# Bidirectional Mamba block followed by a routed mixture-of-experts layer

A Trainium2 kernel in raw Bass, and a series of changes to it. Each change is traced through the code, then its result is given.

The kernel runs 16 units (8 batches, two scan directions each) of 16 scan steps, and every engine walks the same step counter `m` with its own share of the work. PE projects inputs through the PSUM banks `F` and `M`, spreads `du` into slots 2 and 4 of `in_b`, sums states in `Y`, and accumulates each batch's output in `F`. The scalar engine computes decays, normalizations and copies out of PSUM, the vector engine and Pool do products, scans and gating, and SP moves data. The first norms, router logits, sort and expert tiles are threaded into the same loop. Counting semaphores such as `pe_du`, `dve_scan`, `act_xn` and `out_xn` order the engines, and helper functions such as `front_step`, `ln_step` and `out_step` fix at which step each piece is issued.

## The inputs

The reference program's inputs, by name, type and shape:

~~~text
L0_attn_x: float32 [8, 512, 128]
L0_attn_ln_g: float32 [128]
L0_attn_ln_b: float32 [128]
L0_attn_combine_w: float32 [128, 256]
L0_attn_combine_b: float32 [128]
L0_attn_f_in_w: float32 [512, 128]
L0_attn_f_conv_w: float32 [256, 4]
L0_attn_f_conv_b: float32 [256]
L0_attn_f_x_w: float32 [40, 256]
L0_attn_f_dt_w: float32 [256, 8]
L0_attn_f_dt_b: float32 [256]
L0_attn_f_A_log: float32 [256, 16]
L0_attn_f_D: float32 [256]
L0_attn_f_out_w: float32 [128, 256]
L0_attn_b_in_w: float32 [512, 128]
L0_attn_b_conv_w: float32 [256, 4]
L0_attn_b_conv_b: float32 [256]
L0_attn_b_x_w: float32 [40, 256]
L0_attn_b_dt_w: float32 [256, 8]
L0_attn_b_dt_b: float32 [256]
L0_attn_b_A_log: float32 [256, 16]
L0_attn_b_D: float32 [256]
L0_attn_b_out_w: float32 [128, 256]
L0_ffn_router_w: float32 [8, 128]
L0_ffn_gate_w: float32 [8, 352, 128]
L0_ffn_up_w: float32 [8, 352, 128]
L0_ffn_down_w: float32 [8, 128, 352]
~~~

## The kernel

This version passes the check below. Parts that the changes do not touch are left out, as marked.

~~~python
import concourse.bass as bass
from concourse import mybir
from contextlib import ExitStack
F32 = mybir.dt.float32
I32 = mybir.dt.int32
U32 = mybir.dt.uint32
ALU = mybir.AluOpType
ACT = mybir.ActivationFunctionType
AX_X = mybir.AxisListType.X
P = 128
NB, L, H = 8, 512, 128
KB = L // P
NBLK = NB * KB
DI, DS, DR, NTAP = 256, 16, 8, 4
NDBC = DR + 2 * DS
G, DD = 4, 32
R = DS // G
J = DI // DD
RH = 2
NSTEP = J * R // RH
UNITS = 2 * NB
E, IF, IFP = 8, 352, 384
NCH = IFP // P
NTILE = NBLK + E - 1
EPS = 1e-5
LAST = UNITS * NSTEP
NP, NR = 3, 5
NA, NH = 4, 13
LEAD = 2
LATE = 2
CLEAR = 3
WARM, WARM_PAUSE = 16, 4
GATHER_ORDER = (0, 1, 2, 3, 6, 4, 5, 7)
NW, ND = 2, 2
SILU_SET, EXP_SET = "silu_and_others", "natural_log_exp_and_others"
GATE_ON_DVE = (3, 4, 5, 2 * UNITS - 1)
C_ON_DVE = (41, 56, 180, 217, 226, LAST - 1)
C_ID, C_TRI, C_SEL, C_IOTA, C_THR, C_NOTFIRST, C_TILE = 0, 128, 256, 288, 296, 328, 584
C_SPREAD = C_TILE + NTILE
C_END = C_SPREAD + 4 * P
NCOL = 14
def front_step(v, even, odd):
    return NSTEP * v + (odd if v % 2 and v > 1 else even)
def fronts(m, even, odd):
    return [v for v in range(1, UNITS) if front_step(v, even, odd) == m]
def turns(m, k):
    return [b for b in range(1, NB) if NSTEP * 2 * b + k == m]
def ln_step(c, part):
    return (0, 3, 6, 9, 13, 15, 18, 21)[c] + (-3, 0, 2, 3, 3, 4, 5)[part]
def norms(m, part):
    return [c for c in range(NB) if ln_step(c, part) == m]
R0 = ln_step(NB - 1, 6) + 1
F0 = R0 + 29
G0 = F0 + 7 * NTILE // 2 + 14
def tiles_at(m, k, more=0):
    return [n for n in range(NTILE + more) if F0 + 7 * n // 2 + k == m]
def gates_at(m, k):
    return [n for n in tiles_at(m, k) if n % 2 or n == NTILE - 1]
def gather_step(b):
    return G0 + 4 * GATHER_ORDER.index(b)
def gathers(m, k):
    return [b for b in range(NB) if gather_step(b) + k == m]
def out_step(b, k):
    s0 = NSTEP * (2 * b + 1)
    if b < NB - 1:
        return s0 + NSTEP + (12, 12, 12, 12, 10, 13, 13, 12)[k]
    return s0 + (8, 9, 17, 21, 4, 22, 25, 17)[k]
STEPS = max(LAST + 6, out_step(NB - 1, 6) + 1, gather_step(NB - 1) + 10)
def place(s):
    return s // 4, s % 2, (s // 2) % 2
def c_on_pool(m):
    return m + 1 - sum(x <= m for x in C_ON_DVE)
def gates_on_dve(i):
    return sum(x <= i for x in GATE_ON_DVE)
def gates_on_pool(i):
    return i + 1 - gates_on_dve(i)
def c_on_dve(m):
    return sum(x <= m for x in C_ON_DVE)
def mamba_moe_kernel(nc, x, in_wT, conv_wT, x_wT, dt_wT, A_log, out_w, comb_wT, comb_b,
                     col_vectors, router_wT, gate_up, down, consts, out):
    ctx = ExitStack()
    with ctx:
        def sb(name, shape, dt=F32):
            return ctx.enter_context(nc.sbuf_tensor(name, shape, dt))
        def sem(name):
            return ctx.enter_context(nc.semaphore(name))
        def sems(name, n):
            return [sem(f"{name}{i}") for i in range(n)]
        def dram(name, shape, dt=F32):
            return nc.dram_tensor(name, shape, dt, kind="Internal").ap()
# ... lines 91 to 94 left out
        dbc_d = dram("dbc_scratch", (2, NDBC, L))
        def by_batch(t, b):
            return t.rearrange("(b k p) h -> b p k h", b=NB, p=P)[b]
        cst = sb("cst", [P, C_END])
        ones = sb("ones", [P, P])
        w_in = sb("w_in", [P, 2, NTAP + 1, DI])
        w_x = sb("w_x", [P, 2, 2, NDBC])
        w_dt = sb("w_dt", [DR, 2, DI])
        diag_D = sb("diag_D", [P, 4, P])
        w_out = sb("w_out", [P, 2, 2, H])
        cols = sb("cols", [P, 16])
        A_sb = sb("A_sb", [P, 2, J, R])
        rw = sb("rw", [P, E])
        comb_bias = sb("comb_bias", [1, H])
        xn = sb("xn", [P, KB, H])
        xn2 = sb("xn2", [P, KB, H])
        stats = sb("stats", [P, (NB - 1) * KB, 6])
        moments = sb("moments", [P, NB, KB, 2])
        rstd = sb("rstd", [P, NB, 2, KB])
        shift = sb("shift", [P, NB, 2, KB])
        xnT = sb("xnT", [P, L])
        xpad = sb("xpad", [P, L + 6])
        xi = sb("xi", [P, 2, 2, L])
        tmpA = sb("tmpA", [P, 2, L])
# ... lines 119 to 130 left out
        gu_w = sb("gu_w", [P, NW, 2, IFP])
        dn_w = sb("dn_w", [P, ND, NCH, H])
        xs = sb("xs", [P, 2, H])
        xsT = sb("xsT", [P, 2, P])
        th_f = sb("th_f", [P, 3, IFP])
        up_f = sb("up_f", [P, 2, IFP])
        ys = sb("ys", [P, 2, H])
        attn_in = sb("attn_in", [P, 2, KB, H])
        xin = attn_in
        late_in = (xn[:, :, :], attn_in[:, 0, :, :])
        logits = sb("logits", [P, NBLK, E])
        pos_u = sb("pos_u", [P, NBLK], U32)
        ej_i = sb("ej_i", [P, NTILE], I32)
        small = sb("small", [P, 64])
        def bank(name):
            return ctx.enter_context(nc.psum_tensor(name, [P, 512], F32))
        Y, F, M = bank("y"), bank("front"), bank("moe")
        in_b = ctx.enter_context(nc.psum_tensor("in_b", [P, R + 1, L], F32))
        ident = cst[:, C_ID:C_ID + P]
        tri = cst[:, C_TRI:C_TRI + P]
        sel = cst[:, C_SEL:C_SEL + DD]
        def spread(j):
            return cst[:, C_SPREAD + j % 4 * P:C_SPREAD + (j % 4 + 1) * P]
# ... lines 154 to 159 left out
        def conv_bias(d, h):
            return cols[:, 2 * d + h:2 * d + h + 1]
        def dt_bias(d, h):
            return cols[:, 4 + 2 * d + h:5 + 2 * d + h]
        def rows_of(b):
            return gu_w[:, b % 2, :, :].rearrange("p a c -> p (a c)")[:, 0:KB * H].rearrange("p (k h) -> p k h", h=H)
        def scratch(i, n=NBLK * E):
            return gu_w[:, i // 3, :, :].rearrange("p a b -> p (a b)")[:, (i % 3) * 256:(i % 3) * 256 + n]
        in_front, in_back, in_w, in_out, in_all_x = sem("in_front"), sem("in_back"), sem("in_w"), sem("in_out"), sem("in_all_x")
        in_x = sems("in_x", 2)
        out_xn = sem("out_xn")
        in_again = sem("in_again")
        out_dbc = sem("out_dbc")
        in_half, in_bc = sems("in_half", 2), sems("in_bc", 2)
        in_pair = sems("in_pair", NP)
        in_base, out_attn = sem("in_base"), sem("out_attn")
        out_clear = sem("out_clear")
        in_sort, out_sort = sems("in_sort", 2), sems("out_sort", 2)
        in_xs = sems("in_xs", 2)
        in_expert, in_down = sems("in_expert", NW), sems("in_down", ND)
# ... lines 180 to 206 left out
        N_ONE, N_POS, N_TILE_EXPERT = 5, 19, 21
        def wait_delta(e, v, h):
            if v == 0 and h == 0:
                e.wait_ge(dve_delta, 1)
            else:
                e.wait_ge(pool_delta, 2 * v + h)
        def wait_du(e, v, h):
            if v == 0 and h == 0:
                e.wait_ge(dve_du, 1)
            else:
                e.wait_ge(pool_du, 2 * v + h)
        def wait_gated(e, i):
            if i in GATE_ON_DVE:
                e.wait_ge(dve_gated, gates_on_dve(i))
            else:
                e.wait_ge(pool_gated, gates_on_pool(i))
        def wait_bc(e, v):
            if v == 0:
                for h in range(2):
                    e.wait_ge(in_half[h], 16)
            e.wait_ge(in_bc[v % 2], 32 * (v // 2 + 1) - (16 if v % 2 == 0 else 0))
        def du_slot(v, h):
            return 1 + v % 2 if h else 0
        def wait_c(e, m):
            e.wait_ge(pool_C, c_on_pool(m))
            if c_on_dve(m):
                e.wait_ge(dve_C, c_on_dve(m))
        def wait_pair(e, q):
            if q == 0:
                e.wait_ge(act_first, 2)
            else:
                e.wait_ge(in_pair[q % NP], 32 * ((q - 1) // NP + 1 if q % NP else q // NP))
        def sync_program(e):
            e.dma_start(xin[:, 0, :, :], by_batch(x, 0)).then_inc(in_x[0], 16)
            n = NTAP * DI
            flat_cwb = cwb.rearrange("p d k c -> p (d k c)")
            e.dma_start(ident, consts[:, C_ID:C_ID + P]).then_inc(in_front, 16)
            e.dma_start(inw_t[:, 0, :], in_wT[:, 0, :]).then_inc(in_front, 16)
            e.dma_start(flat_cwb[:, 0:n], conv_wT[0:n].unsqueeze(0).broadcast_to([P, n])).then_inc(in_front, 16)
            e.dma_start(cols[:, 0:NCOL], col_vectors).then_inc(in_front, 16)
            e.dma_start(w_x[:, :, :, :], x_wT).then_inc(in_w, 16)
            e.dma_start(w_dt[:, :, :], dt_wT).then_inc(in_w, 16)
            e.dma_start(A_sb[:, :, :, :], A_log).then_inc(in_w, 16)
            e.dma_start(x_rest, x[KB * P:, :].rearrange("(n p) h -> p n h", p=P)).then_inc(in_all_x, 16)
            e.dma_start(cst[:, P:], consts[:, P:]).then_inc(in_back, 16)
            e.dma_start(outw_t, out_w).then_inc(in_out, 16)
            e.dma_start(combw_t, comb_wT).then_inc(in_out, 16)
            e.dma_start(rw[:, :], router_wT).then_inc(in_out, 16)
            e.dma_start(comb_bias[:, :], comb_b).then_inc(in_out, 16)
            e.dma_start(inw_t[:, 1, :], in_wT[:, 1, :]).then_inc(in_back, 16)
            e.dma_start(flat_cwb[:, n:], conv_wT[n:].unsqueeze(0).broadcast_to([P, n])).then_inc(in_back, 16)
            def store_norm(c):
                e.wait_ge(act_xn, c + 1)
                e.dma_start(by_batch(xn_d, c), xn[:, :, :]).then_inc(out_xn, 16)
            def load_again(b):
                e.wait_ge(pe_x_turned, b)
                e.dma_start(xn2[:, :, :], by_batch(x, b)).then_inc(in_again, 16)
            def store_dbc(v):
                e.wait_ge(act_dbc, v + 1)
                if v >= 2:
                    wait_bc(e, v - 2)
                e.dma_start(dbc_d[v % 2], dbc).then_inc(out_dbc, 16)
            def load_bc(v):
# ... lines 270 to 273 left out
                if v >= 2:
                    e.wait_ge(dve_mult, NSTEP * (v - 1))
                    wait_c(e, NSTEP * (v - 1) - 1)
                if v == 0:
                    for h in range(2):
# ... lines 279 to 282 left out
                for dst, row in ((B_rep, DR), (C_rep, DR + DS))[0 if v else 1:]:
                    e.dma_start(dst[:, k, :, :].rearrange("p r t -> p (r t)"),
                                dbc_d[k, row:row + DS, :].rearrange("(g r) t -> g (r t)", g=G)
                                .unsqueeze(0).broadcast_to([DD, G, R * L])).then_inc(in_bc[k], 16)
            def load_pair(v, p):
                q = 4 * v + p
                wait_delta(e, v, p // 2)
                for j in range(2):
# ... lines 291 to 293 left out
                    e.dma_start(delta_rep[:, (2 * q + j) % NR, :], tmpA[c:c + DD, p // 2, :]
                                .unsqueeze(1).broadcast_to([DD, G, L])).then_inc(in_pair[q % NP], 16)
            store_dbc(0)
            load_bc(0)
# ... lines 298 to 300 left out
            def clear_sorted(n):
                w = min(KB, NTILE - n)
                if n == 0:
                    e.wait_ge(pool_zero, 1)
                e.dma_start(flat[:, n:n + w, :],
                            up_f[:, :, :].rearrange("p a c -> p (a c)")[:, 0:w * H].rearrange(
                                "p (n h) -> p n h", h=H)).then_inc(out_clear, 16)
            for m in range(STEPS):
                u, s = divmod(m, NSTEP)
                for c in norms(m, 0):
                    if c >= 1:
                        if c >= 2:
                            e.wait_ge(act_xn, c - 1)
                        if c == 2:
                            e.wait_ge(act_xn2, 1)
                        e.dma_start(xin[:, c % 2, :, :], by_batch(x, c)).then_inc(in_x[c % 2], 16)
                if CLEAR <= m and KB * (m - CLEAR) < NTILE:
                    clear_sorted(KB * (m - CLEAR))
# ... lines 319 to 334 left out
                for b in range(NB):
                    if NSTEP * (2 * b + 1) + (NSTEP - 2 if b < NB - 1 else -2) == m:
                        if b >= 1:
                            e.wait_ge(pe_base, b)
                        e.dma_start(x_in[:, :, :], by_batch(x, b)).then_inc(in_base, 16)
                for b in range(NB):
                    if out_step(b, 6) == m:
                        e.wait_ge(act_out, b + 1)
                        dst = out if b >= NB - LATE else attn_d
                        e.dma_start(by_batch(dst, b), xnT[:, :].rearrange("p (k h) -> p k h", k=KB)).then_inc(out_attn, 16)
                for c in range(NB):
                    if R0 + 5 + 20 * c // 8 == m:
                        e.wait_ge(out_xn, 16 * (c + 1))
                        if c >= 2:
                            e.wait_ge(out_sort[c % 2], 64 * (c // 2))
                        e.wait_ge(act_xn, NB)
                        e.dma_start(attn_in[:, c % 2, :, :], by_batch(xn_d, c)).then_inc(in_sort[c % 2], 16)
                for n in tiles_at(m, 0):
                    if n == 0:
                        e.wait_ge(out_sort[0], 256)
                        e.wait_ge(out_sort[1], 256)
                        e.wait_ge(dve_route, N_TILE_EXPERT)
# ... lines 357 to 374 left out
                for b in gathers(m, 5):
                    if b < NB - LATE:
                        e.wait_ge(act_fin, b + 1)
                        e.dma_start(by_batch(out, b), attn_in[:, b % 2, :, :]).then_inc(out_fin[b % 2], 16)
                for b in gathers(m, 0):
                    if b < NB - LATE:
# ... lines 381 to 383 left out
                        else:
                            e.wait_ge(out_sort[b % 2], 256)
                        e.dma_start(attn_in[:, b % 2, :, :], by_batch(attn_d, b)).then_inc(in_attn[b % 2], 16)
            e.wait_ge(out_attn, 16 * NB)
            for k in range(2):
                e.wait_ge(out_fin[k], 16 * (NB - LATE) // 2)
        def tensor_program(e):
            def turn_xn(c):
                e.wait_ge(act_xn, c + 1)
                if c == 0:
                    e.wait_ge(act_z, 2)
                else:
                    e.wait_ge(act_logits, c)
                for k in range(KB):
                    i = e.transpose(M[:, k * P:(k + 1) * P], xn[:, k, :], ident)
                i.then_inc(pe_xn_turned, 1)
            def router(c):
                e.wait_ge(act_xnT, c + 1)
                for k in range(KB):
                    i = e.matmul(M[:, k * E:(k + 1) * E], xnT[:, k * P:(k + 1) * P], rw[:, :], start=True, stop=True)
                i.then_inc(pe_logits, 1)
            def turn_x(b):
                e.wait_ge(act_xn2, b + 1)
                if b == 0:
                    e.wait_ge(dve_xn2, 1)
                    e.wait_ge(in_front, 64)
                else:
                    e.wait_ge(act_z, 2 * (2 * b - 1) + 2)
                    if b >= 2:
                        e.wait_ge(act_out, b - 1)
                for k in range(KB):
                    i = e.transpose(F[:, k * P:(k + 1) * P], xn2[:, k, :], ident)
                i.then_inc(pe_x_turned, 1)
            def in_proj(v, h, part):
                b, d = divmod(v, 2)
                if part:
                    pass
                elif h and not v:
                    e.wait_ge(dve_win, 2)
                elif h:
                    e.wait_ge(act_xin, 2 * v - 1)
                elif d == 0 and h == 0:
                    e.wait_ge(act_xpad, b + 1)
                    if v == 0:
                        e.wait_ge(dve_win, 1)
                elif v:
                    if v == 1:
                        e.wait_ge(pool_win, 2)
                    e.wait_ge(act_z, 2 * (v - 1) + 2)
                for k in range(2 * part, 2 * part + 2):
                    at = k if d == 0 else 2 * (NTAP - 1) - k
                    i = e.matmul((M if v == 0 and h else F)[:, :], w_in[:, d, k, h * P:(h + 1) * P], xpad[:, at:at + L],
                                 start=(k == 0), stop=(k == NTAP - 1))
                if part:
                    i.then_inc(pe_in, 1)
# ... lines 439 to 449 left out
            def x_proj(v):
                d = v % 2
                if v == 0:
                    e.wait_ge(in_w, 48)
                for h in range(2):
                    e.wait_ge(act_xi, 2 * v + h + 1)
                    i = e.matmul(F[0:NDBC, :], w_x[:, d, h, :], xi[:, v % 2, h, :], start=(h == 0), stop=(h == 1))
                i.then_inc(pe_dbc, 1)
            def dt_proj(v, h):
                d = v % 2
                if h and v:
                    e.wait_ge(act_dt, 2 * v + 1)
                else:
                    e.wait_ge(act_dbc, v + 1)
                e.matmul((M if v == 0 and h else F)[:, :], w_dt[:, d, h * P:(h + 1) * P], dbc[0:DR, :], start=True, stop=True).then_inc(pe_dt, 1)
            def spread_du(v, j):
                wait_du(e, v, j // 4)
                if J * v + j >= 2:
                    e.wait_ge(dve_scan, 2 * (J * v + j - 1))
                e.matmul(in_b[:, 2 + 2 * (j % 2), :], spread(j), du[:, du_slot(v, j // 4), :],
                         start=True, stop=True).then_inc(pe_du, 1)
            def first_pair(j):
                e.wait_ge(in_back, 48)
                wait_delta(e, 0, 0)
                e.wait_ge(act_dt, j + 1)
                e.matmul((F, M)[j][:, :], spread(j), tmpA[:, 0, :], start=True, stop=True).then_inc(pe_first, 1)
            def first_skip():
                e.wait_ge(dve_diag, 1)
                e.wait_ge(dve_wout, 1)
                e.matmul(Y[:, :], diag_D[:, 0, :], xi[:, 0, 0, :], start=True, stop=False,
                         skip_group_check=True).then_inc(pe_skip, 1)
# ... lines 481 to 490 left out
            def sum_states(u, h, rh, groups=(0, 1, 2, 3), signal=True):
                m = NSTEP * u + 8 * h
                wait_c(e, m + 2 * groups[-1] + rh)
                for r in range(RH):
                    for c in groups:
                        i = e.matmul(Y[c * DD:(c + 1) * DD, :], sel, hs[:, (m + 2 * c + rh) % NH, r * L:(r + 1) * L],
                                     start=False, stop=(rh == 1 and r == RH - 1), skip_group_check=True)
                if signal:
                    i.then_inc(pe_y, 1)
# ... lines 500 to 509 left out
            def residual_mm(b):
                e.wait_ge(act_base, b + 1)
                e.matmul(F[:, :], ident, x_in[:, :, :].rearrange("p k h -> p (k h)"),
                         start=False, stop=False, skip_group_check=True).then_inc(pe_base, 1)
            def experts_mm(b):
                e.wait_ge(in_late[b - (NB - LATE)], 64)
                e.matmul(F[:, :], ident, late_in[b - (NB - LATE)].rearrange("p k h -> p (k h)"),
                         start=False, stop=False, skip_group_check=True).then_inc(pe_late, 1)
            def final_mm(b):
                if b:
# ... lines 520 to 526 left out
                e.matmul(M[:, :], ident, rows_of(b).rearrange("p k h -> p (k h)"),
                         start=False, stop=True).then_inc(pe_fin, 1)
            def out_mm(b, q):
                wait_gated(e, 4 * b + q)
                for k in range(KB):
                    i = e.matmul(F[:, k * H:(k + 1) * H], yg[:, q // 2, q % 2, k * P:(k + 1) * P],
                                 w_out[:, q // 2, q % 2, :], start=False, stop=(q == 3), skip_group_check=True)
                i.then_inc(pe_out, 1)
# ... lines 535 to 547 left out
                for h in range(2):
                    i = e.matmul(Y[:, (2 * d + h) * H:(2 * d + h + 1) * H], outw_t[:, d, h * P:(h + 1) * P],
                                 combw_t[:, d, :], start=True, stop=True)
            i.then_inc(pe_wout, 1)
            for _ in range(WARM_PAUSE):
                e.matmul(in_b[:, 0, 0:P], ones[:, :], ones[:, :], start=True, stop=True)
            first_pair(0)
            spread_du(0, 0)
            first_pair(1)
            first_skip()
            for m in range(STEPS):
                u, s = divmod(m, NSTEP)
                for i in range(1, 2 * UNITS):
                    if 8 * i + 8 == m:
                        skip(i)
                if m == 0:
                    z_proj(0, 0)
                    z_proj(0, 1)
                for v in fronts(m, -16, -16):
                    if v > 1:
                        in_proj(v, 0, 0)
                for v in fronts(m, -15, -15):
                    if v == 1:
                        in_proj(v, 0, 0)
                    in_proj(v, 0, 1)
                for v in fronts(m, -14, -14):
                    in_proj(v, 1, 0)
                for v in fronts(m, -13, -13):
                    in_proj(v, 1, 1)
                if m >= 12 and m - 12 < LAST - 8 and (m - 12) % 8 == 0:
                    u2, s2 = divmod(m - 12, NSTEP)
                    sum_states(u2, s2 // 8, 0)
                for v in fronts(m, -10, -11):
                    x_proj(v)
                for b in turns(m, -18):
                    turn_x(b)
                if m % 2 and m + 1 < LAST:
                    v, k = divmod(m + 1, NSTEP)
                    spread_du(v, k // 2)
                for n in tiles_at(m, 8):
                    w = n % NW
                    e.wait_ge(act_xsT, n + 1)
                    if n:
                        e.wait_ge(act_up, n)
                    if n >= 3:
                        e.wait_ge(act_ys, n - 2)
                    e.wait_ge(in_expert[w], 16 * (n // NW + 1))
                    for c in range(NCH):
                        i = e.matmul(M[:, c * P:(c + 1) * P], gu_w[:, w, 0, c * P:(c + 1) * P], xsT[:, n % 2, :],
                                     start=True, stop=True)
                    i.then_inc(pe_gate, 1)
                    if n + 1 < NTILE:
                        e.wait_ge(in_xs[(n + 1) % 2], 16 * ((n + 1) // 2 + 1))
                        e.transpose(M[:, IFP:IFP + P], xs[:, (n + 1) % 2, :], ident).then_inc(pe_xs, 1)
                for c in norms(m, 4):
                    turn_xn(c)
# ... lines 604 to 636 left out
                    z_proj(v, 1)
                for b in range(NB):
                    if b >= NB - LATE and out_step(b, 7) == m:
                        experts_mm(b)
                    for q in range(4):
                        if out_step(b, q) == m:
                            out_mm(b, q)
                for v in fronts(m, -10, -11):
                    dt_proj(v, 0)
                for v in fronts(m, -9, -10):
                    dt_proj(v, 1)
                for c in norms(m, 5):
                    router(c)
                if m == R0 + 3:
                    e.wait_ge(dve_route, N_ONE)
                    e.matmul(M[:, 0:256], tri, scratch(0), start=True, stop=True)
                    e.matmul(M[:, 256:512], ones[:, :], scratch(0), start=True, stop=True).then_inc(pe_route, 1)
                if m == F0 + 5:
                    e.wait_ge(dve_route, N_TILE_EXPERT)
                    e.wait_ge(in_xs[0], 16)
                    e.transpose(M[:, IFP:IFP + P], xs[:, 0, :], ident).then_inc(pe_xs, 1)
                for rh in range(RH):
                    if m == LAST + 0 + rh:
# ... lines 660 to 664 left out
        def scalar_program(e):
            def inverse_root(first, n):
                e.wait_ge(dve_norm, 4 * min(first, 1) + 4)
                r = rstd[:, first:first + n, :, :].rearrange("p c i k -> p (c i k)")
                e.activation(r, r, ACT.Ln).then_inc(act_rstd, 1)
                e.wait_ge(act_rstd, 2 * min(first, 1) + 1)
                e.activation(r, r, ACT.Exp, scale=-0.5).then_inc(act_rstd, 1)
            def normalize(dst, src, c, i, done, n=KB):
                for k in range(n):
                    o = e.activation(dst[:, k, :], src[:, k, :], ACT.Identity, scale=rstd[:, c, i, k:k + 1],
                                     bias=shift[:, c, i, k:k + 1])
                o.then_inc(done, 1)
            def norm_one(c):
                e.wait_ge(dve_shift, min(c, 1) + 1)
                e.wait_ge(in_x[c % 2], 16 * (c // 2 + 1))
                if c:
                    e.wait_ge(out_xn, 16 * c)
                    e.wait_ge(pe_xn_turned, c)
                normalize(xn, xin[:, c % 2, :, :], c, 0, act_xn)
            def residual(b):
                if b == 0:
                    e.wait_ge(act_rstd, 4)
                    e.wait_ge(dve_shift, 2)
                    e.activation(root1[:, :, :], rstd[:, :, 0, :], ACT.Identity, bias=1.0).then_inc(act_root1, 1)
                    e.wait_ge(act_root1, 1)
                e.wait_ge(in_base, 16 * (b + 1))
                for k in range(KB):
                    o = e.activation(x_in[:, k, :], x_in[:, k, :], ACT.Identity, scale=root1[:, b, k:k + 1],
                                     bias=shift[:, b, 0, k:k + 1])
                o.then_inc(act_base, 1)
            def norm_two(b):
                e.wait_ge(dve_shift, min(b, 1) + 1)
                if b == 0:
                    e.wait_ge(in_x[0], 16)
                else:
                    e.wait_ge(in_again, 16 * b)
                normalize(xn2, xn2 if b else xin[:, 0, :, :], b, 1, act_xn2, KB if b else 2)
            def turned_xn(c):
                e.wait_ge(pe_xn_turned, c + 1)
                e.copy(xnT[:, :], M[:, :]).then_inc(act_xnT, 1)
            def keep_logits(c):
                e.wait_ge(pe_logits, c + 1)
                e.copy(logits[:, c * KB:(c + 1) * KB, :].rearrange("p k e -> p (k e)"),
                       M[:, 0:KB * E]).then_inc(act_logits, 1)
            def turned_x(b):
                e.wait_ge(pe_x_turned, b + 1)
# ... lines 711 to 717 left out
            def first_xi(h):
                e.wait_ge(pe_in, h + 1)
                e.activation(xi[:, 0, h, :], (F, M)[h][:, :], ACT.Silu, bias=conv_bias(0, h)).then_inc(act_xi, 1)
            def keep_xi(v, h):
                e.wait_ge(pe_in, 2 * v + h + 1)
                if v >= 2:
                    e.wait_ge(pe_skip, 2 * (v - 2) + 2)
                    wait_du(e, v - 2, 1)
                e.activation(xi[:, v % 2, h, :], F[:, :], ACT.Identity, bias=conv_bias(v % 2, h)).then_inc(act_xin, 1)
            def keep_z(v, h):
                e.wait_ge(pe_z, 2 * v + h + 1)
                if v >= 2:
                    wait_gated(e, 2 * (v - 2) + h)
                e.copy(zs[:, v % 2, h, :], (M if v == 0 and h else F)[:, :]).then_inc(act_z, 1)
            def silu(v):
                if v < UNITS:
# ... lines 734 to 739 left out
            def dbc_out(v):
                e.wait_ge(pe_dbc, v + 1)
                if v >= 1:
                    wait_delta(e, v - 1, 1)
                e.copy(dbc, F[0:NDBC, :]).then_inc(act_dbc, 1)
            def dt_out(v, h):
                e.wait_ge(pe_dt, 2 * v + h + 1)
                if h:
                    e.wait_ge(out_dbc, 16 * (v + 1))
                if v >= 1:
                    wait_pair(e, 4 * (v - 1) + 2 * h)
                    wait_pair(e, 4 * (v - 1) + 2 * h + 1)
                t = M if v == 0 and h else F
                if v and h == 0:
                    e.activation(tmpB[:, h, :], t[:, :], ACT.Identity, bias=dt_bias(v % 2, h)).then_inc(act_dt, 1)
                else:
                    e.activation(tmpA[:, h, :], t[:, :], ACT.Relu, bias=dt_bias(v % 2, h))
                    e.activation(tmpB[:, h, :], t[:, :], ACT.Abs, bias=dt_bias(v % 2, h)).then_inc(act_dt, 1)
# ... lines 758 to 766 left out
            def next_y(i):
                u, h = divmod(i, 2)
                e.wait_ge(pe_y, 2 * i + 2)
                if u >= 2:
                    e.wait_ge(pe_out, i - 3)
                e.copy(yg[:, u % 2, h, :], Y[:, :]).then_inc(act_y, 1)
            def decay(m):
                u, s = divmod(m, NSTEP)
                p, rh, jj = place(s)
                q, d = 4 * u + p, u % 2
                if q == 0:
                    e.wait_ge(act_first, jj + 1)
                elif s % 4 == 0:
                    wait_pair(e, q)
                if m == 0:
                    e.wait_ge(act_A, 2)
                    e.wait_ge(dve_const, 4)
                if m >= NA:
                    e.wait_ge(dve_scan, m - NA + 1)
                src = delta_rep[:, (2 * q + jj) % NR, 1:L] if d == 0 else delta_rep[:, (2 * q + jj) % NR, 0:L - 1]
                for r in range(RH):
                    i = e.activation(dA[:, m % NA, r * L + 1:(r + 1) * L], src, ACT.Exp,
                                     scale=A_sb[:, d, 2 * p + jj, RH * rh + r:RH * rh + r + 1])
                i.then_inc(act_decay, 1)
            held = []
            def table(name):
                if held[-1:] != [name]:
                    e.preload_act_table_set(name)
                    held.append(name)
# ... lines 796 to 812 left out
            for j in range(2):
                e.wait_ge(pe_first, j + 1)
                e.copy(delta_rep[:, j, :], (F, M)[j][:, :]).then_inc(act_first, 1)
                if j == 0:
                    for m in range(2):
                        decay(m)
                    softplus(0, 1)
            for m in range(2, LEAD):
                decay(m)
            for m in range(STEPS):
                if m == 0:
                    keep_z(0, 0)
                    keep_z(0, 1)
                for v in fronts(m, -14, -14):
                    keep_xi(v, 0)
                for v in fronts(m, -10, -11):
                    dbc_out(v)
                for v in fronts(m, -8, -8):
                    dt_out(v, 1)
                for c in norms(m, 6):
                    keep_logits(c)
                if m == R0 - 1:
                    e.wait_ge(act_logits, NB)
                    e.copy(M[:, 0:256], logits[:, :, :].rearrange("p k e -> p (k e)")).then_inc(act_route, 1)
                    e.copy(M[:, 256:512].rearrange("p (k e) -> p k e", e=E),
                           cst[:, C_IOTA:C_IOTA + E].unsqueeze(1).broadcast_to([P, NBLK, E])).then_inc(act_route, 1)
                for v in fronts(m, -7, -7):
                    keep_z(v, 0)
                for v in fronts(m, -9, -9):
                    dt_out(v, 0)
                for n in tiles_at(m, 11, 2):
                    if n < NTILE:
                        e.wait_ge(pe_up, n + 1)
                        if n == 0:
                            e.wait_ge(out_clear, 160)
                        if n >= 2:
                            e.wait_ge(pool_acted, n - 1)
                        e.copy(up_f[:, n % 2, :], M[:, 0:IFP]).then_inc(act_up, 1)
                    if n >= 2:
                        e.wait_ge(pe_down, n - 1)
                        if n >= 4:
                            e.wait_ge(out_ys[n % 2], 16 * ((n - 2) // 2))
                        e.copy(ys[:, n % 2, :], M[:, IFP:IFP + H]).then_inc(act_ys, 1)
                for b in range(NB):
                    if out_step(b, 4) - 1 == m:
# ... lines 858 to 864 left out
                for n in tiles_at(m, 9):
# ... lines 866 to 872 left out
                    else:
                        e.copy(th_f[:, n % 3, :], M[:, 0:IFP]).then_inc(act_gate, 1)
                    if n + 1 < NTILE:
                        if n >= 1:
                            e.wait_ge(pe_up, n)
                        e.copy(xsT[:, (n + 1) % 2, :], M[:, IFP:IFP + P]).then_inc(act_xsT, 1)
                    if n % 2:
                        e.wait_ge(act_gate, n + 1)
                        t = th_f[:, (n - 1) % 3, :]
                        e.activation(t, t, ACT.Silu).then_inc(act_thf, 2)
                for c in norms(m, 5):
                    turned_xn(c)
                for v in range(1, UNITS + 1):
                    if front_step(v, -12, -12) == m:
                        table(SILU_SET)
                        silu(v)
                if m + LEAD < LAST:
                    table(EXP_SET)
                    decay(m + LEAD)
                for c in norms(m, 1):
                    norm_one(c)
                for b in gathers(m, 7):
                    if b < NB - LATE:
                        e.wait_ge(pe_fin, b + 1)
                        e.copy(attn_in[:, b % 2, :, :].rearrange("p k h -> p (k h)"), M[:, :]).then_inc(act_fin, 1)
                for v in fronts(m, -8, -9):
                    table(EXP_SET)
                    softplus(v, 0)
                if m % 8 == 6 and m >= 8:
                    if m // 8 - 1 not in GATE_ON_DVE:
                        next_y(m // 8 - 1)
                for b in range(NB):
                    if out_step(b, 5) == m:
# ... lines 906 to 908 left out
                        else:
                            e.wait_ge(out_attn, 16 * b)
                        e.copy(xnT[:, :], F[:, :]).then_inc(act_out, 1)
                if m == F0 + 6:
                    e.wait_ge(pe_xs, 1)
                    e.copy(xsT[:, 0, :], M[:, IFP:IFP + P]).then_inc(act_xsT, 1)
                for b in turns(m, -20):
                    norm_two(b)
# ... lines 917 to 919 left out
        def vector_program(e):
# ... lines 921 to 934 left out
            def shifts(first, n):
                e.wait_ge(act_rstd, 2 * min(first, 1) + 2)
                for i in range(2):
                    o = e.scalar_tensor_tensor(shift[:, first:first + n, i, :], rstd[:, first:first + n, i, :], -1.0,
                                               moments[:, first:first + n, :, 0], ALU.mult, ALU.mult)
                o.then_inc(dve_shift, 1)
# ... lines 941 to 983 left out
            def gate(i):
# ... lines 985 to 989 left out
                e.tensor_tensor(yg[:, u % 2, h, :], Y[:, :], zs[:, u % 2, h, :], ALU.mult).then_inc(dve_gated, 1)
            def route(part):
                one, val, pref, tmp = (scratch(i) for i in range(4))
                rank, cum = M[:, 0:256], M[:, 256:512]
# ... lines 994 to 997 left out
                if part == 0:
                    e.wait_ge(act_logits, NB)
                    e.tensor_reduce(best, logits[:, :, :], AX_X, ALU.max).then_inc(dve_route, 1)
                elif part == 1:
                    e.wait_ge(dve_route, 1)
                    e.wait_ge(act_route, 2)
                    e.tensor_tensor(val.rearrange(ke, e=E), rank.rearrange(ke, e=E),
                                    best.unsqueeze(2).broadcast_to([P, NBLK, E]), ALU.is_ge).then_inc(dve_route, 1)
                elif part == 2:
                    e.wait_ge(dve_route, 2)
# ... lines 1008 to 1081 left out
            for i in range(4):
                e.tensor_scalar(diag_D[:, i, :], ident, cols[:, 8 + i:9 + i], None, ALU.mult).then_inc(dve_diag, 1)
            e.wait_ge(in_all_x, 16)
            moments_of(1, NB - 1, x_rest, 4)
# ... lines 1086 to 1108 left out
        def gpsimd_program(e):
# ... lines 1110 to 1124 left out
            for m in range(STEPS):
                u, s = divmod(m, NSTEP)
                for b in gathers(m, 2):
                    i = b - (NB - LATE)
                    if b == 0:
                        e.wait_ge(out_ys[0], 16 * (NTILE + 1) // 2)
                        e.wait_ge(out_ys[1], 16 * (NTILE // 2))
                    if i < 0:
                        if b >= 2:
                            e.wait_ge(pe_fin, b - 1)
                    elif i == 0:
                        e.wait_ge(out_xn, 16 * NB)
                        e.wait_ge(pe_xn_turned, NB)
                    else:
                        e.wait_ge(out_fin[0], 16 * (NB - LATE) // 2)
                    for k in range(KB):
                        at = bass.IndirectOffsetOnAxis(ap=pos_u[:, b * KB + k:b * KB + k + 1], axis=0)
                        if i < 0:
                            e.indirect_dma_start(out=rows_of(b)[:, k, :], out_offset=None, in_=ffn_d,
                                                 in_offset=at).then_inc(in_gather[b % 2], 16)
                        else:
# ... lines 1146 to 1172 left out
                for c in range(NB):
                    for k in range(KB):
                        if R0 + 6 + (20 * c + 5 * k) // 8 == m:
# ... lines 1176 to 1180 left out
                            e.indirect_dma_start(
                                out=sorted_d, out_offset=bass.IndirectOffsetOnAxis(
                                    ap=pos_u[:, c * KB + k:c * KB + k + 1], axis=0),
                                in_=attn_in[:, c % 2, k, :], in_offset=None).then_inc(out_sort[c % 2], 16)
        block = ctx.enter_context(nc.Block())
        block.sync(sync_program)
# ... lines 1187 to 1190 left out
def shape_constants():
    import numpy as np
    c = np.zeros((P, C_END), np.float32)
    c[:, C_ID:C_ID + P] = np.eye(P)
    c[:, C_TRI:C_TRI + P] = np.triu(np.ones((P, P)), 1)
    c[:, C_SEL:C_SEL + DD] = np.repeat(np.eye(DD), G, axis=0)
    c[:, C_IOTA:C_IOTA + E] = np.arange(E)
    c[:, C_THR:C_THR + NBLK] = P * np.arange(NBLK)
    c[:, C_NOTFIRST:C_NOTFIRST + E * NBLK] = np.tile(np.arange(NBLK) > 0, E)
    c[:, C_TILE:C_TILE + NTILE] = np.arange(NTILE)
    c[:, C_SPREAD:C_SPREAD + 4 * P] = np.repeat(np.eye(P), G, axis=1)
    return c
def kernel(**inputs):
# ... lines 1204 to 1207 left out
    def both(name, lay):
        return np.ascontiguousarray(np.stack([lay(a[f"L0_attn_{d}_{name}"]) for d in "fb"]))
    def halves(v):
        return v.reshape(2, P).T
# ... lines 1212 to 1226 left out
        "comb_b": a["L0_attn_combine_b"].reshape(1, H),
        "col_vectors": np.concatenate(
            [both(n, halves).transpose(1, 0, 2).reshape(P, 4) for n in ("conv_b", "dt_b", "D")]
            + [a["L0_attn_ln_g"].reshape(P, 1), a["L0_attn_ln_b"].reshape(P, 1)], axis=1),
        "router_wT": a["L0_ffn_router_w"].T,
        "gate_up": gate_up.reshape(E, P, 2 * IFP),
        "down": down.reshape(E, NCH, P, H).transpose(0, 2, 1, 3).reshape(E, P, NCH * H),
        "consts": shape_constants(),
    }
    nc = bacc.Bacc("TRN2", target_bir_lowering=False, num_devices=1)
    fed, args = {}, []
    for name, v in arrays.items():
        v = np.ascontiguousarray(v)
        fed["in_" + name] = v
        args.append(nc.dram_tensor("in_" + name, v.shape, mybir.dt.from_np(v.dtype), kind="ExternalInput").ap())
    out = nc.dram_tensor("out_0", (NBLK * P, H), F32, kind="ExternalOutput").ap()
    mamba_moe_kernel(nc, *args, out)
    r = run_bass_kernel_spmd(nc, [fed], core_ids=[0])
    return r.results[0]["out_0"].reshape(NB, L, H)
~~~

## The check

Each version is built for the chip and then run in the instruction-level simulator with its race detector on. The run must end, and the outputs must be finite and agree with the reference within bounds. A version can fail by a data race (a PSUM bank conflict among them), a semaphore race, a deadlock, NaN or inf, wrong values, a read of memory that it has not written, or a refusal by the build. The simulator fills memory that was never written with NaN and refuses most reads of bytes that still belong to an earlier tile.

## Change 1, to the kernel above

This one passes the check and is taken as given; a later change starts from it.

~~~diff
--- before.py
+++ after.py
@@ -106,7 +106,7 @@
         A_sb = sb("A_sb", [P, 2, J, R])
         rw = sb("rw", [P, E])
         comb_bias = sb("comb_bias", [1, H])
-        xn = sb("xn", [P, KB, H])
+        xn = sb("xn", [P, 2, KB, H])
         xn2 = sb("xn2", [P, KB, H])
         stats = sb("stats", [P, (NB - 1) * KB, 6])
         moments = sb("moments", [P, NB, KB, 2])
@@ -137,7 +137,7 @@
         ys = sb("ys", [P, 2, H])
         attn_in = sb("attn_in", [P, 2, KB, H])
         xin = attn_in
-        late_in = (xn[:, :, :], attn_in[:, 0, :, :])
+        late_in = (xn[:, 0, :, :], attn_in[:, 0, :, :])
         logits = sb("logits", [P, NBLK, E])
         pos_u = sb("pos_u", [P, NBLK], U32)
         ej_i = sb("ej_i", [P, NTILE], I32)
@@ -167,7 +167,7 @@
             return gu_w[:, i // 3, :, :].rearrange("p a b -> p (a b)")[:, (i % 3) * 256:(i % 3) * 256 + n]
         in_front, in_back, in_w, in_out, in_all_x = sem("in_front"), sem("in_back"), sem("in_w"), sem("in_out"), sem("in_all_x")
         in_x = sems("in_x", 2)
-        out_xn = sem("out_xn")
+        out_xn = sems("out_xn", 2)
         in_again = sem("in_again")
         out_dbc = sem("out_dbc")
         in_half, in_bc = sems("in_half", 2), sems("in_bc", 2)
@@ -257,7 +257,7 @@
             e.dma_start(flat_cwb[:, n:], conv_wT[n:].unsqueeze(0).broadcast_to([P, n])).then_inc(in_back, 16)
             def store_norm(c):
                 e.wait_ge(act_xn, c + 1)
-                e.dma_start(by_batch(xn_d, c), xn[:, :, :]).then_inc(out_xn, 16)
+                e.dma_start(by_batch(xn_d, c), xn[:, c % 2, :, :]).then_inc(out_xn[c % 2], 16)
             def load_again(b):
                 e.wait_ge(pe_x_turned, b)
                 e.dma_start(xn2[:, :, :], by_batch(x, b)).then_inc(in_again, 16)
@@ -344,7 +344,7 @@
                         e.dma_start(by_batch(dst, b), xnT[:, :].rearrange("p (k h) -> p k h", k=KB)).then_inc(out_attn, 16)
                 for c in range(NB):
                     if R0 + 5 + 20 * c // 8 == m:
-                        e.wait_ge(out_xn, 16 * (c + 1))
+                        e.wait_ge(out_xn[c % 2], 16 * (c // 2 + 1))
                         if c >= 2:
                             e.wait_ge(out_sort[c % 2], 64 * (c // 2))
                         e.wait_ge(act_xn, NB)
@@ -395,7 +395,7 @@
                 else:
                     e.wait_ge(act_logits, c)
                 for k in range(KB):
-                    i = e.transpose(M[:, k * P:(k + 1) * P], xn[:, k, :], ident)
+                    i = e.transpose(M[:, k * P:(k + 1) * P], xn[:, c % 2, k, :], ident)
                 i.then_inc(pe_xn_turned, 1)
             def router(c):
                 e.wait_ge(act_xnT, c + 1)
@@ -554,6 +554,7 @@
             first_pair(0)
             spread_du(0, 0)
             first_pair(1)
+            spread_du(0, 1)
             first_skip()
             for m in range(STEPS):
                 u, s = divmod(m, NSTEP)
@@ -571,9 +572,11 @@
                         in_proj(v, 0, 0)
                     in_proj(v, 0, 1)
                 for v in fronts(m, -14, -14):
-                    in_proj(v, 1, 0)
+                    if v > 1:
+                        in_proj(v, 1, 0)
                 for v in fronts(m, -13, -13):
-                    in_proj(v, 1, 1)
+                    if v > 1:
+                        in_proj(v, 1, 1)
                 if m >= 12 and m - 12 < LAST - 8 and (m - 12) % 8 == 0:
                     u2, s2 = divmod(m - 12, NSTEP)
                     sum_states(u2, s2 // 8, 0)
@@ -581,9 +584,13 @@
                     x_proj(v)
                 for b in turns(m, -18):
                     turn_x(b)
-                if m % 2 and m + 1 < LAST:
+                if m % 2 and m > 1 and m + 1 < LAST:
                     v, k = divmod(m + 1, NSTEP)
                     spread_du(v, k // 2)
+                for v in fronts(m, -13, -13):
+                    if v == 1:
+                        in_proj(v, 1, 0)
+                        in_proj(v, 1, 1)
                 for n in tiles_at(m, 8):
                     w = n % NW
                     e.wait_ge(act_xsT, n + 1)
@@ -643,7 +650,7 @@
                             out_mm(b, q)
                 for v in fronts(m, -10, -11):
                     dt_proj(v, 0)
-                for v in fronts(m, -9, -10):
+                for v in fronts(m, -9, -9):
                     dt_proj(v, 1)
                 for c in norms(m, 5):
                     router(c)
@@ -677,10 +684,10 @@
             def norm_one(c):
                 e.wait_ge(dve_shift, min(c, 1) + 1)
                 e.wait_ge(in_x[c % 2], 16 * (c // 2 + 1))
-                if c:
-                    e.wait_ge(out_xn, 16 * c)
-                    e.wait_ge(pe_xn_turned, c)
-                normalize(xn, xin[:, c % 2, :, :], c, 0, act_xn)
+                if c >= 2:
+                    e.wait_ge(out_xn[c % 2], 16 * (c // 2))
+                    e.wait_ge(pe_xn_turned, c - 1)
+                normalize(xn[:, c % 2, :, :], xin[:, c % 2, :, :], c, 0, act_xn)
             def residual(b):
                 if b == 0:
                     e.wait_ge(act_rstd, 4)
@@ -820,9 +827,6 @@
             for m in range(2, LEAD):
                 decay(m)
             for m in range(STEPS):
-                if m == 0:
-                    keep_z(0, 0)
-                    keep_z(0, 1)
                 for v in fronts(m, -14, -14):
                     keep_xi(v, 0)
                 for v in fronts(m, -10, -11):
@@ -889,6 +893,9 @@
                 if m + LEAD < LAST:
                     table(EXP_SET)
                     decay(m + LEAD)
+                if m == 0:
+                    keep_z(0, 0)
+                    keep_z(0, 1)
                 for c in norms(m, 1):
                     norm_one(c)
                 for b in gathers(m, 7):
@@ -1133,7 +1140,8 @@
                         if b >= 2:
                             e.wait_ge(pe_fin, b - 1)
                     elif i == 0:
-                        e.wait_ge(out_xn, 16 * NB)
+                        for k in range(2):
+                            e.wait_ge(out_xn[k], 8 * NB)
                         e.wait_ge(pe_xn_turned, NB)
                     else:
                         e.wait_ge(out_fin[0], 16 * (NB - LATE) // 2)
@@ -1233,7 +1241,8 @@
         "down": down.reshape(E, NCH, P, H).transpose(0, 2, 1, 3).reshape(E, P, NCH * H),
         "consts": shape_constants(),
     }
-    nc = bacc.Bacc("TRN2", target_bir_lowering=False, num_devices=1)
+    nc = bacc.Bacc("TRN2", target_bir_lowering=False, num_devices=1,
+                   dynamic_dma_scratch_size=4096)
     fed, args = {}, []
     for name, v in arrays.items():
         v = np.ascontiguousarray(v)
~~~

## Change 2, on top of change 1

~~~diff
--- before.py
+++ after.py
@@ -63,7 +63,7 @@
 def out_step(b, k):
     s0 = NSTEP * (2 * b + 1)
     if b < NB - 1:
-        return s0 + NSTEP + (12, 12, 12, 12, 10, 13, 13, 12)[k]
+        return s0 + NSTEP + (11, 11, 12, 12, 10, 13, 13, 12)[k]
     return s0 + (8, 9, 17, 21, 4, 22, 25, 17)[k]
 STEPS = max(LAST + 6, out_step(NB - 1, 6) + 1, gather_step(NB - 1) + 10)
 def place(s):
@@ -554,7 +554,6 @@
             first_pair(0)
             spread_du(0, 0)
             first_pair(1)
-            spread_du(0, 1)
             first_skip()
             for m in range(STEPS):
                 u, s = divmod(m, NSTEP)
~~~

The change moves `out_mm(b, 0)` and `out_mm(b, 1)` one step earlier for all batches but the last, and removes the `spread_du(0, 1)` call ahead of the main loop. Two things are to be checked: whether the earlier `out_mm` calls follow the matmuls that open their group in `F`, and whether every `spread_du` that `pe_du` must count is issued exactly once.

Entries 0 to 3 of the tuple time `out_mm`, 5 the copy, 6 the store and 7 `experts_mm`. Entry 4, left for the start of the group, stays 10, step 32b + 42. The two moved quarters fall at step 32b + 43, so they still come later on PE.

Ahead of the loop only `spread_du(0, 0)` is left. The line `if m % 2 and m > 1 and m + 1 < LAST:` first holds at m = 3, where divmod(4, 16) gives `spread_du(0, 2)`. Tile 1 gets no call: 1 + 126 = 127 calls stand for 128 tiles.

Tile 1 belongs in `in_b[:, 4, :]`, and steps 2 and 3 use it, since `place(2)` is (0, 0, 1). The loop's first write to slot 4 is `spread_du(0, 3)` at m = 5, which waits `dve_scan >= 4`, so for steps 0 to 3. `spread_du(0, 2)` needs only `dve_scan >= 2`, and it raises `pe_du` to 2, the count that tile order gives to tile 1. The product of step 2 therefore reads slot 4 of `in_b` before any matmul has written it.

Verdict: it reads memory that it has not written, or goes out of bounds.

Result: the version read memory that it had not written, or went out of bounds.

~~~text
RuntimeError: Attempt to read data for psum tensor in_b (id: 4) accessed memory that's uninitialized
~~~

## Change 3, to the kernel above

This one passes the check and is taken as given; a later change starts from it.

~~~diff
--- before.py
+++ after.py
@@ -46,9 +46,11 @@
 def turns(m, k):
     return [b for b in range(1, NB) if NSTEP * 2 * b + k == m]
 def ln_step(c, part):
-    return (0, 3, 6, 9, 13, 15, 18, 21)[c] + (-3, 0, 2, 3, 3, 4, 5)[part]
+    return (1, 3, 6, 9, 13, 15, 18, 21)[c] + (-3, 0, 2, 3, 3, 4, 5)[part]
 def norms(m, part):
     return [c for c in range(NB) if ln_step(c, part) == m]
+def routers(m):
+    return [c for c in range(NB) if ln_step(c, 5) // 2 * 2 + 1 == m]
 R0 = ln_step(NB - 1, 6) + 1
 F0 = R0 + 29
 G0 = F0 + 7 * NTILE // 2 + 14
@@ -554,6 +556,7 @@
             first_pair(0)
             spread_du(0, 0)
             first_pair(1)
+            spread_du(0, 1)
             first_skip()
             for m in range(STEPS):
                 u, s = divmod(m, NSTEP)
@@ -571,9 +574,11 @@
                         in_proj(v, 0, 0)
                     in_proj(v, 0, 1)
                 for v in fronts(m, -14, -14):
-                    in_proj(v, 1, 0)
+                    if v > 1:
+                        in_proj(v, 1, 0)
                 for v in fronts(m, -13, -13):
-                    in_proj(v, 1, 1)
+                    if v > 1:
+                        in_proj(v, 1, 1)
                 if m >= 12 and m - 12 < LAST - 8 and (m - 12) % 8 == 0:
                     u2, s2 = divmod(m - 12, NSTEP)
                     sum_states(u2, s2 // 8, 0)
@@ -581,9 +586,13 @@
                     x_proj(v)
                 for b in turns(m, -18):
                     turn_x(b)
-                if m % 2 and m + 1 < LAST:
+                if m % 2 and m > 1 and m + 1 < LAST:
                     v, k = divmod(m + 1, NSTEP)
                     spread_du(v, k // 2)
+                for v in fronts(m, -13, -13):
+                    if v == 1:
+                        in_proj(v, 1, 0)
+                        in_proj(v, 1, 1)
                 for n in tiles_at(m, 8):
                     w = n % NW
                     e.wait_ge(act_xsT, n + 1)
@@ -643,9 +652,9 @@
                             out_mm(b, q)
                 for v in fronts(m, -10, -11):
                     dt_proj(v, 0)
-                for v in fronts(m, -9, -10):
+                for v in fronts(m, -9, -9):
                     dt_proj(v, 1)
-                for c in norms(m, 5):
+                for c in routers(m):
                     router(c)
                 if m == R0 + 3:
                     e.wait_ge(dve_route, N_ONE)
@@ -820,22 +829,12 @@
             for m in range(2, LEAD):
                 decay(m)
             for m in range(STEPS):
-                if m == 0:
-                    keep_z(0, 0)
-                    keep_z(0, 1)
                 for v in fronts(m, -14, -14):
                     keep_xi(v, 0)
                 for v in fronts(m, -10, -11):
                     dbc_out(v)
                 for v in fronts(m, -8, -8):
                     dt_out(v, 1)
-                for c in norms(m, 6):
-                    keep_logits(c)
-                if m == R0 - 1:
-                    e.wait_ge(act_logits, NB)
-                    e.copy(M[:, 0:256], logits[:, :, :].rearrange("p k e -> p (k e)")).then_inc(act_route, 1)
-                    e.copy(M[:, 256:512].rearrange("p (k e) -> p k e", e=E),
-                           cst[:, C_IOTA:C_IOTA + E].unsqueeze(1).broadcast_to([P, NBLK, E])).then_inc(act_route, 1)
                 for v in fronts(m, -7, -7):
                     keep_z(v, 0)
                 for v in fronts(m, -9, -9):
@@ -889,6 +888,16 @@
                 if m + LEAD < LAST:
                     table(EXP_SET)
                     decay(m + LEAD)
+                if m == 0:
+                    keep_z(0, 0)
+                    keep_z(0, 1)
+                for c in norms(m, 6):
+                    keep_logits(c)
+                if m == R0 - 1:
+                    e.wait_ge(act_logits, NB)
+                    e.copy(M[:, 0:256], logits[:, :, :].rearrange("p k e -> p (k e)")).then_inc(act_route, 1)
+                    e.copy(M[:, 256:512].rearrange("p (k e) -> p k e", e=E),
+                           cst[:, C_IOTA:C_IOTA + E].unsqueeze(1).broadcast_to([P, NBLK, E])).then_inc(act_route, 1)
                 for c in norms(m, 1):
                     norm_one(c)
                 for b in gathers(m, 7):
~~~

## Change 4, on top of change 3

~~~diff
--- before.py
+++ after.py
@@ -46,13 +46,13 @@
 def turns(m, k):
     return [b for b in range(1, NB) if NSTEP * 2 * b + k == m]
 def ln_step(c, part):
-    return (1, 3, 6, 9, 13, 15, 18, 21)[c] + (-3, 0, 2, 3, 3, 4, 5)[part]
+    return 3 * c + 1 + (-3, 0, 2, 3, 3, 4, 5)[part]
 def norms(m, part):
     return [c for c in range(NB) if ln_step(c, part) == m]
 def routers(m):
     return [c for c in range(NB) if ln_step(c, 5) // 2 * 2 + 1 == m]
 R0 = ln_step(NB - 1, 6) + 1
-F0 = R0 + 29
+F0 = R0 + 28
 G0 = F0 + 7 * NTILE // 2 + 14
 def tiles_at(m, k, more=0):
     return [n for n in range(NTILE + more) if F0 + 7 * n // 2 + k == m]
@@ -65,7 +65,7 @@
 def out_step(b, k):
     s0 = NSTEP * (2 * b + 1)
     if b < NB - 1:
-        return s0 + NSTEP + (12, 12, 12, 12, 10, 13, 13, 12)[k]
+        return s0 + NSTEP + (11, 11, 12, 12, 10, 13, 13, 12)[k]
     return s0 + (8, 9, 17, 21, 4, 22, 25, 17)[k]
 STEPS = max(LAST + 6, out_step(NB - 1, 6) + 1, gather_step(NB - 1) + 10)
 def place(s):
~~~

The change spaces the norm steps evenly three apart, sets `F0` to `R0 + 28`, and moves `out_mm(b, 0)` and `out_mm(b, 1)` one step earlier for all batches but the last. Two things are to be checked: whether `norm_one`, `turn_xn`, `router` and `keep_logits` wait without a cycle at the new steps, and whether the earlier `out_mm` calls follow the matmuls opening their group in `F`.

`norm_one(c)` runs at scalar step 3c + 1, `turn_xn(c)` at PE step 3c + 4, `turned_xn(c)` at scalar step 3c + 5, `router(c)` at PE step 3c + 5 for even c and 3c + 6 for odd c, `keep_logits(c)` at scalar step 3c + 6. `norm_one(c)` waits for `turn_xn(c - 1)` at PE step 3c + 1, which waits for `keep_logits(c - 2)` at scalar step 3c. `keep_logits(c)` waits for `router(c)`, which waits for `turned_xn(c)`, one scalar step earlier. Each chain ends at an earlier scalar line. `R0` is 28, and `keep_logits(7)` at 27 = `R0 - 1` stands before `e.wait_ge(act_logits, NB)`. `F0` is 56, as 27 + 29 was.

In `out_step`, entries 0 to 3 time `out_mm`, 5 the copy, 6 the store and 7 `experts_mm`; entry 4, left for the start of the group, is 10. That is step 32b + 42, and the moved quarters are at 32b + 43, issued later on the same engine. The TensorE page of the Trainium skill states that matmuls start and complete in program order, so `start=False` still adds to an open group.

Verdict: it passes the check.

Result: the version passed the check.

## Change 5, on top of change 4

~~~diff
--- before.py
+++ after.py
@@ -65,7 +65,7 @@
 def out_step(b, k):
     s0 = NSTEP * (2 * b + 1)
     if b < NB - 1:
-        return s0 + NSTEP + (11, 11, 12, 12, 10, 13, 13, 12)[k]
+        return s0 + NSTEP + (12, 12, 12, 12, 10, 13, 13, 12)[k]
     return s0 + (8, 9, 17, 21, 4, 22, 25, 17)[k]
 STEPS = max(LAST + 6, out_step(NB - 1, 6) + 1, gather_step(NB - 1) + 10)
 def place(s):
~~~

The change moves `out_mm(b, 0)` and `out_mm(b, 1)` one step later for all batches but the last, so that all four quarters share a step. Two things are to be checked: whether every wait on `pe_out` before a `yg` slot is rewritten can be met without a cycle, and whether all matmuls into `F`, `experts_mm` included, finish before `F` is copied to `xnT`.

Outside `GATE_ON_DVE`, `next_y(i)` runs at scalar step 8i + 14 and, from i = 4 on, waits `pe_out >= i - 3`, the increment of the quarter that last read its `yg` slot. For i = 4b + 4 that is step 32b + 46, and `out_mm(b, 0)` is now at PE step 32b + 44; the halves after it follow 8 steps apart. Halves 4 and 5 are gated on DVE instead, and the quarters that read their slots before them, `out_mm(0, 0)` and `out_mm(0, 1)`, wait for halves 0 and 1, which come earlier. In the other direction `out_mm(b, 3)` waits for half 4b + 3, whose place in that scalar schedule is 32b + 38. At b = 6 `experts_mm(6)` now precedes quarters 0 and 1 in PE step 236, and it waits for a gather due at Pool step `gather_step(6) + 2` = 224. Both directions point to earlier steps, so no circle forms.

In step 32b + 44 the PE loop issues `experts_mm` where due, then q = 0, 1, 2, 3. `out_mm(b, 3)` carries the stop and increment 4b + 4 of `pe_out`, at the same step as in the version it starts from. PE completes matmuls in program order, so that increment covers the moved quarters and `experts_mm(6)`. The copy stays at 32b + 45. Batch 7 keeps 248, 249, 257, 261 and its copy at 262, with `experts_mm(7)` at 257.

Verdict: it passes the check.

Result: the version passed the check.
